# A change to a kernel

A Trainium2 kernel in Tile for eight cores. Each change is traced through the code before it is run; then its result is given, and at the end why.

## The inputs

From the reference program:

~~~python
kernel_name = 'mk_seq_postln_d2_jaxref_r8_e5665c'
~~~

The reference program's inputs, by name, type and shape, before any split over the cores:

~~~text
L0_attn_x: bfloat16 [8, 256, 128]
L0_attn_Wq: bfloat16 [128, 1024]
L0_attn_Wkv: bfloat16 [128, 512]
L0_attn_Wo: bfloat16 [1024, 128]
L0_attn_bo: bfloat16 [128]
L0_ffn_weight: bfloat16 [128, 128]
L0_ffn_bias: bfloat16 [128]
L1_attn_w_in_local: bfloat16 [384, 128]
L1_attn_b_in_local: bfloat16 [384]
L1_attn_w_out_local: bfloat16 [128, 128]
L1_attn_b_out_local: bfloat16 [128]
L1_attn_w_in_global: bfloat16 [384, 128]
L1_attn_b_in_global: bfloat16 [384]
L1_attn_w_out_global: bfloat16 [128, 128]
L1_attn_b_out_global: bfloat16 [128]
L1_ffn_Wr: bfloat16 [128, 8]
L1_ffn_br: bfloat16 [8]
L1_ffn_W1: bfloat16 [8, 128, 256]
L1_ffn_b1: bfloat16 [8, 256]
L1_ffn_W2: bfloat16 [8, 256, 128]
L1_ffn_b2: bfloat16 [8, 128]
~~~

## The kernel

This version passes the check below. Lines that stand in the diff are not repeated here, as marked.

~~~python
from concourse import mybir
# ... lines 2 to 13 stand in the diff
    p = np.arange(128)
    tok = np.arange(256)
    inv = 1.0 / 10000.0 ** (np.arange(0, 64, 2, dtype=np.float32) / np.float32(64))
    ang = (tok[None, :].astype(np.float32) * inv[p % 32][:, None].astype(np.float32)).astype(np.float64)
    cs = np.concatenate([np.cos(ang), np.sin(ang)], 1)
    ident = np.eye(128)
    seg = np.zeros((128, 8))
    for t in range(2):
# ... lines 22 to 54 stand in the diff
            return ps.tile([128, 512 if dt == F32 else 1024], dt, name=name, tag="m", bufs=2)
        def psS(name):
            return ps.tile([128, 1024], F32, name=name, tag="S", bufs=2)
        def psO(name):
            return ps.tile([128, 1024], F32, name=name, tag="O", bufs=1)
# ... lines 60 to 275 stand in the diff
                T.matmul(pl[:, c * 128:(c + 1) * 128], wlT[:, c], x2T[t][:], start=(c == 0), stop=False)
            for c in range(2):
                T.matmul(pl[:, c * 128:(c + 1) * 128], bqm[:, c], e0, start=False, stop=False)
# ... lines 279 to 288 stand in the diff
                bank = (pa if r < 2 else pb)[:, (r % 2) * 512:(r % 2) * 512 + 128]
                for s in range(2):
                    T.matmul(bank[s * 64:(s + 1) * 64], qk[r * 32:(r + 1) * 32, 2, s * 64:(s + 1) * 64],
                             qk[r * 32:(r + 1) * 32, 0:2, s * 64:(s + 1) * 64], start=True, stop=True,
# ... lines 293 to 321 stand in the diff
            T.matmul(pg[:, 0:4], bq[:, 0:128], e0[:, 0:4], start=False, stop=False)
            T.matmul(pg[:, 4:8], wgT[:, 1], mT[:], start=False, stop=False)
# ... lines 324 to 423 stand in the diff
~~~

## The check

Each version is built for the chip and then run in the instruction-level simulator with its race detector on. The run must end, and the outputs must be finite and agree with the reference within bounds. A version can fail by a data race, a semaphore race, a deadlock, NaN or inf, wrong values, a read of memory that it has not written, or a refusal by the build. The simulator fills memory that was never written with NaN and refuses most reads of bytes that still belong to an earlier tile. Tile gives a tile its slot at its first write; tiles of one tag take their slots in the order in which the code first writes them, while other ready work may be reordered; a deadlock over slots is found when the kernel is built. The race detector takes semaphore waits and drains, with what follows from them, as order. Queue order serves between TensorE's matmuls and transposes, except in the row-tile case below; on another engine it does not order a compute instruction's write after an earlier compute instruction's read, whatever the distance. It also counts as data races, when nothing orders them, two engines on one PSUM bank and 32-partition quadrant, reads included; two matmuls from different row tiles of one tiling mode into one bank and quadrant; and two Pool instructions in which different Q7 cores both read or both write the same 16 partitions, the cores being counted from each operand's start partition. A wait on an engine's compute instruction covers its earlier compute instructions. Most reads of SBUF or PSUM bytes last written under another tensor's name are refused, padding included.

## Change 1, to the kernel above

~~~diff
--- before.py
+++ after.py
@@ -2,12 +2,14 @@
 import concourse.bass as bass
 import numpy as np
 import ml_dtypes
+from concourse.replica_groups import logical_to_physical_core_id, CoreAddress, get_dma_mask_from_physical
 F32 = mybir.dt.float32
 F16 = mybir.dt.float16
 BF = mybir.dt.bfloat16
 A = mybir.AluOpType
 AF = mybir.ActivationFunctionType
 AX = mybir.AxisListType
+ET = mybir.EngineType
 def input_shard_spec():
     return {"L0_attn_x": (("core_a", "core_b", "hbm"), None, None)}
 def _consts():
@@ -22,33 +24,32 @@
         for s in range(2):
             seg[s * 64:(s + 1) * 64, t * 4 + t * 2 + s] = 1.0 / 64
     onehot = np.zeros((128, 256))
+    gmask = np.zeros((128, 4))
+    nmask = np.zeros((128, 128))
     for h in range(4):
+        gmask[h * 32:(h + 1) * 32, h] = 1.0
+        nmask[h * 4:(h + 1) * 4, h * 32:(h + 1) * 32] = 1.0
         for i in range(4):
             onehot[h * 4 + i, i * 64:(i + 1) * 64] = 1.0
-    gmask = np.zeros((128, 4))
-    for h in range(4):
-        gmask[h * 32:(h + 1) * 32, h] = 1.0
-    nmask = np.zeros((128, 128))
-    for h in range(4):
-        nmask[h * 4:(h + 1) * 4, h * 32:(h + 1) * 32] = 1.0
-    f16 = np.concatenate([cs, ident, seg, onehot, gmask, nmask], 1).astype(np.float16)
     e0 = np.zeros((128, 128))
     e0[0:2] = 1.0
+    f16 = np.concatenate([ident, seg, onehot, gmask, nmask], 1).astype(np.float16)
     cmask = np.zeros((128, 2, 128))
     cmask[:, 0, :] = ((np.arange(128) // 16) % 2 == 0)[None, :]
     cmask[:, 1, :] = ((np.arange(128) // 16) % 2 == 1)[None, :]
     bf = np.concatenate([ident, e0, cmask.reshape(128, 256)], 1).astype(ml_dtypes.bfloat16)
-    blk = np.zeros((8, 8, 256))
-    for e in range(8):
-        blk[e, e] = -1e30
-    return f16, bf, blk.reshape(8, 2048).astype(ml_dtypes.bfloat16)
+    blk = np.zeros((128, 2, 256))
+    for b in range(4):
+        for el in range(2):
+            blk[32 * b + 2 * b + el, el] = -1e30
+    return cs.astype(np.float16), f16, bf, blk.reshape(128, 512).astype(ml_dtypes.bfloat16)
 def kernel(tc, ins, outs):
     nc = tc.nc
     V, S, G, T, D = nc.vector, nc.scalar, nc.gpsimd, nc.tensor, nc.sync
-    cf, cb, cblk = _consts()
+    ccs, cf, cb, cblk = _consts()
+    d_cs = nc.inline_tensor(ccs, "ccs")
     d_cf, d_cb, d_blk = nc.inline_tensor(cf, "cf16"), nc.inline_tensor(cb, "cbf"), nc.inline_tensor(cblk, "cblk")
     with tc.sbuf_pool(name="sb", bufs=1) as sb, tc.sbuf_pool(name="wk", bufs=2) as wk, tc.psum_pool(name="ps", bufs=2) as ps:
-        S.preload_act_table_set("natural_log_exp_and_others")
         def st(shape, dt, name):
             return sb.tile(shape, dt, name=name)
         def pm(name, dt=F32):
@@ -60,216 +61,279 @@
         x = st([128, 2, 128], BF, "x")
         wkv = st([128, 512], BF, "wkv")
         wq = st([128, 1024], BF, "wq")
+        cst = st([128, 512], F16, "cst")
         kf = st([128, cf.shape[1]], F16, "kf")
         kb = st([128, cb.shape[1]], BF, "kb")
         wo = st([128, 8, 128], BF, "wo")
         wf = st([128, 128], BF, "wf")
         wl = st([128, 3, 128], BF, "wl")
         wg = st([128, 3, 128], BF, "wg")
-        wol = st([128, 128], BF, "wol")
-        wog = st([128, 128], BF, "wog")
+        wol = st([128, 2, 128], BF, "wol")
         wr = st([128, 8], BF, "wr")
         w1 = st([128, 8, 256], BF, "w1")
         w2 = st([128, 8, 2, 128], BF, "w2")
-        brow = st([128, 128 * 9], BF, "brow")
-        bm = st([128, 8, 256], BF, "bm")
+        brow = st([128, 1544], BF, "brow")
+        bm = st([128, 512], BF, "bm")
         b2 = st([128, 128], BF, "b2")
-        V.memset(brow[:], 0.0)
-        G.memset(bm[:], 0.0)
-        G.memset(b2[:], 0.0)
+        fb = st([128, 128], BF, "fb")
         D.dma_start(out=x[:], in_=ins["L0_attn_x"][0].rearrange("(t p) d -> p t d", p=128))
         D.dma_start(out=kb[:], in_=d_cb[:, :])
         D.dma_start(out=wkv[:], in_=ins["L0_attn_Wkv"][:, :])
-        D.dma_start(out=wq[:], in_=ins["L0_attn_Wq"][:, :])
+        D.dma_start(out=cst[:], in_=d_cs[:, :])
+        S.dma_start(out=wq[:], in_=ins["L0_attn_Wq"][:, :])
+        S.preload_act_table_set("natural_log_exp_and_others")
+        D.dma_start(out=wf[:], in_=ins["L0_ffn_weight"][:, :])
         D.dma_start(out=kf[:], in_=d_cf[:, :])
-        D.dma_start(out=wo[:], in_=ins["L0_attn_Wo"].rearrange("(p c) d -> p c d", c=8))
-        D.dma_start(out=wf[:], in_=ins["L0_ffn_weight"][:, :])
+        D.dma_start(out=wo[:], in_=ins["L0_attn_Wo"].rearrange("(c p) d -> p c d", p=128))
         D.dma_start(out=wl[:], in_=ins["L1_attn_w_in_local"].rearrange("(c p) k -> p c k", p=128))
         D.dma_start(out=wg[:], in_=ins["L1_attn_w_in_global"].rearrange("(c p) k -> p c k", p=128))
-        D.dma_start(out=wol[:], in_=ins["L1_attn_w_out_local"][:, :])
-        D.dma_start(out=wog[:], in_=ins["L1_attn_w_out_global"][:, :])
+        D.dma_start(out=wol[:, 0], in_=ins["L1_attn_w_out_local"][:, :])
+        D.dma_start(out=wol[:, 1], in_=ins["L1_attn_w_out_global"][:, :])
         D.dma_start(out=w1[:], in_=ins["L1_ffn_W1"].rearrange("e d h -> d e h"))
         D.dma_start(out=w2[:], in_=ins["L1_ffn_W2"].rearrange("e (p c) d -> p e c d", c=2))
-        BO, BFF, BQL, BVL, BOL, BQG, BR = 0, 128, 256, 512, 640, 768, 1024 + 128
-        brow2 = st([128, 384 + 8], BF, "brow2")
-        V.memset(brow2[:], 0.0)
-        def row(dst, name, lo, hi):
-            G.dma_start(out=dst, in_=ins[name][lo:hi].unsqueeze(0))
-        row(brow[0:1, 0:128], "L0_attn_bo", 0, 128)
-        row(brow[0:1, 128:256], "L0_ffn_bias", 0, 128)
-        row(brow[0:1, 256:384], "L1_attn_b_in_local", 0, 128)
-        row(brow[0:1, 384:512], "L1_attn_b_in_local", 0, 128)
-        row(brow[0:1, 512:640], "L1_attn_b_in_local", 256, 384)
-        row(brow[0:1, 640:768], "L1_attn_b_out_local", 0, 128)
-        row(brow[1:2, 640:768], "L1_attn_b_out_global", 0, 128)
-        row(brow[0:1, 768:1152], "L1_attn_b_in_global", 0, 384)
-        row(brow2[0:1, 0:8], "L1_ffn_br", 0, 8)
+        G.memset(brow[:], 0.0)
+        G.memset(b2[:], 0.0)
+        def row(lo, n, name, src=0, p=0):
+            G.dma_start(out=brow[p:p + 1, lo:lo + n], in_=ins[name][src:src + n].unsqueeze(0))
+        BO, BQL, BVL, BOL, BQG, BR = 0, 128, 384, 512, 640, 1024
+        row(BO, 128, "L0_attn_bo")
+        row(BQL, 128, "L1_attn_b_in_local")
+        row(BQL + 128, 128, "L1_attn_b_in_local")
+        row(BVL, 128, "L1_attn_b_in_local", 256)
+        row(BOL, 128, "L1_attn_b_out_local")
+        row(BOL, 128, "L1_attn_b_out_global", 0, 1)
+        row(BQG, 384, "L1_attn_b_in_global")
+        row(BR, 8, "L1_ffn_br")
+        G.dma_start(out=fb[:], in_=ins["L0_ffn_bias"][:].unsqueeze(0).broadcast_to([128, 128]))
         G.dma_start(out=wr[:], in_=ins["L1_ffn_Wr"][:, :])
-        G.dma_start(out=bm[0:8], in_=d_blk[:, :].rearrange("e (f h) -> e f h", f=8))
-        G.dma_start(out=bm[32:40], in_=ins["L1_ffn_b1"][:, :].unsqueeze(1).broadcast_to([8, 8, 256]))
-        G.dma_start(out=b2[32:40, :], in_=ins["L1_ffn_b2"][:, :])
-        cs = kf[:, 0:512].rearrange("p (c i) -> p c i", c=2)
-        idh = kf[:, 512:640]
-        segm = kf[:, 640:648]
-        oneh = kf[:, 648:904]
-        gmask = kf[:, 904:908]
-        nmask = kf[:, 908:1036]
+        D.dma_start(out=bm[:], in_=d_blk[:, :])
+        for e in range(8):
+            r = 34 * (e // 2) + 8 + e % 2
+            G.dma_start(out=bm[r:r + 1, (e % 2) * 256:(e % 2) * 256 + 256], in_=ins["L1_ffn_b1"][e:e + 1, :])
+        G.dma_start(out=b2[8:16, :], in_=ins["L1_ffn_b2"][:, :])
+        cs = cst[:].rearrange("p (c i) -> p c i", c=2)
+        idh = kf[:, 0:128]
+        segm = kf[:, 128:136]
+        oneh = kf[:, 136:392]
+        gmask = kf[:, 392:396]
+        nmask = kf[:, 396:524]
         idb = kb[:, 0:128]
         e0 = kb[:, 128:256]
         cmask = kb[:, 256:512].rearrange("p (a f) -> p a f", a=2)
-        wkr = st([128, 4, 64], BF, "wkr")
-        wk4 = wkv[:, 0:256].rearrange("p (g f) -> p g f", g=4)
-        G.tensor_scalar(wkr[:, :, 0:32], wk4[:, :, 32:64], -1.0, None, A.mult)
-        G.tensor_copy(wkr[:, :, 32:64], wk4[:, :, 0:32])
         xT = st([128, 256], BF, "xT")
         pxT = pm("pxT", BF)
         for t in range(2):
             T.transpose(pxT[:, t * 128:(t + 1) * 128], x[:, t, :], idb)
         V.tensor_copy(xT[:], pxT[:, 0:256])
-        kt = st([128, 2, 2, 256], F16, "kt")
-        for P in range(2):
-            pk = pm("pk")
-            T.matmul(pk[:, 0:256], wkv[:, P * 128:(P + 1) * 128], xT[:], start=True, stop=False)
-            T.matmul(pk[:, 256:512], wkr[:].rearrange("p g f -> p (g f)")[:, P * 128:(P + 1) * 128], xT[:], start=False, stop=True)
-            t1 = wk.tile([128, 2, 256], F16, name="t1")
-            t2 = wk.tile([128, 2, 256], F16, name="t2")
-            V.tensor_tensor(t1[:], pk[:, 0:256].unsqueeze(1).broadcast_to([128, 2, 256]), cs, A.mult)
-            V.tensor_tensor(t2[:], pk[:, 256:512].unsqueeze(1).broadcast_to([128, 2, 256]), cs, A.mult)
-            V.tensor_tensor(kt[:, P, 0], t1[:, 0], t2[:, 1], A.add)
-            V.tensor_tensor(kt[:, P, 1], t1[:, 1], t2[:, 0], A.subtract)
+        wkr = st([128, 4, 64], BF, "wkr")
+        wk4 = wkv[:, 0:256].rearrange("p (g f) -> p g f", g=4)
+        V.tensor_scalar(wkr[:, :, 0:32], wk4[:, :, 32:64], -1.0, None, A.mult)
+        V.tensor_copy(wkr[:, :, 32:64], wk4[:, :, 0:32])
         wqp = st([128, 2, 4, 2, 64], BF, "wqp")
         for P in range(2):
             V.tensor_copy(wqp[:, P], wq[:, P * 512:(P + 1) * 512].rearrange("p (a m d) -> p m a d", a=2, m=4))
+        kt = st([128, 2, 2, 256], F16, "kt")
         va = st([128, 2, 4, 65], F16, "va")
         G.memset(va[:, :, :, 64:65], 1.0)
+        vl = [st([128, 8, 17], F16, "vl%d" % t) for t in range(2)]
+        vg = st([4, 129], F16, "vg")
+        RMs = [st([128, 4, 32], F16, "RM%d" % t) for t in range(2)]
+        for t in range(2):
+            G.memset(vl[t][:, :, 16:17], 1.0)
+            G.memset(RMs[t][:], 0.0)
+        G.memset(vg[:, 128:129], 1.0)
+        qcs = {}
+        def q_mm(dst, t, P):
+            for m in range(4):
+                T.matmul(dst[:, m * 128:(m + 1) * 128], wqp[:, P, m].rearrange("p a d -> p (a d)"), xT[:, t * 128:(t + 1) * 128], start=(m == 0), stop=(m == 3))
+        def q_evac(src, t, P, eng):
+            q16 = wk.tile([128, 4, 128], F16, name="q16")
+            S.activation(q16[:], src.rearrange("p (m i) -> p m i", m=4), AF.Copy)
+            qc = st([128, 2, 4, 128], F16, "qcs%d%d" % (t, P))
+            for c in range(2):
+                eng.tensor_tensor(qc[:, c], q16[:], cs[:, c, t * 128:(t + 1) * 128].unsqueeze(1).broadcast_to([128, 4, 128]), A.mult)
+            qcs[t, P] = qc
+        def k_evac(src, P):
+            k16 = wk.tile([128, 2, 256], F16, name="k16")
+            S.activation(k16[:].rearrange("p a i -> p (a i)"), src, AF.Copy)
+            t1 = wk.tile([128, 2, 256], F16, name="t1")
+            t2 = wk.tile([128, 2, 256], F16, name="t2")
+            V.tensor_tensor(t1[:], k16[:, 0].unsqueeze(1).broadcast_to([128, 2, 256]), cs, A.mult)
+            V.tensor_tensor(t2[:], k16[:, 1].unsqueeze(1).broadcast_to([128, 2, 256]), cs, A.mult)
+            V.tensor_tensor(kt[:, P, 0], t1[:, 0], t2[:, 1], A.add)
+            V.tensor_tensor(kt[:, P, 1], t1[:, 1], t2[:, 0], A.subtract)
+        pK = psS("pK")
+        pQ = psS("pQ")
+        for P in range(2):
+            T.matmul(pK[:, P * 512:P * 512 + 256], wkv[:, P * 128:(P + 1) * 128], xT[:], start=True, stop=False)
+            T.matmul(pK[:, P * 512 + 256:P * 512 + 512], wkr[:].rearrange("p g f -> p (g f)")[:, P * 128:(P + 1) * 128], xT[:], start=False, stop=True)
+            k_evac(pK[:, P * 512:P * 512 + 512], P)
+            q_mm(pQ[:, P * 512:(P + 1) * 512], 0, P)
+            q_evac(pQ[:, P * 512:(P + 1) * 512], 0, P, V)
+        pv = psO("pv")
         for j in range(2):
-            pv = pm("pv")
-            T.matmul(pv[:, 0:256], xT[:, j * 128:(j + 1) * 128], wkv[:, 256:512], start=True, stop=True)
-            S.activation(va[:, j, :, 0:64], pv[:, 0:256].rearrange("p (g f) -> p g f", g=4), AF.Copy)
-        def transp_w(dst, src, n, name):
-            pw = pm(name, BF)
-            for c in range(n):
-                T.transpose(pw[:, c * 128:(c + 1) * 128], src[:, c, :], idb)
-            V.tensor_copy(dst, pw[:, 0:n * 128].rearrange("p (c k) -> p c k", c=n))
+            T.matmul(pv[:, j * 512:j * 512 + 256], xT[:, j * 128:(j + 1) * 128], wkv[:, 256:512], start=True, stop=True)
+        S.activation(va[:, :, :, 0:64], pv[:].rearrange("p (j f) -> p j f", j=2)[:, :, 0:256].rearrange("p j (g f) -> p j g f", g=4), AF.Copy)
+        O = [st([128, 16, 64], F16, "O%d" % t) for t in range(2)]
+        OT = [st([128, 8, 128], F16, "OT%d" % t) for t in range(2)]
+        Pt, pos = {}, {}
+        def s_exp(t, P, j):
+            pS = psS("pS")
+            qc = qcs[t, P]
+            for c in range(2):
+                for a in range(2):
+                    T.matmul(pS[:, a * 512:(a + 1) * 512], kt[a * 64:(a + 1) * 64, P, c, j * 128:(j + 1) * 128],
+                             qc[a * 64:(a + 1) * 64, c].rearrange("p m i -> p (m i)"), start=(c == 0), stop=(c == 1))
+            pp = wk.tile([128, 2, 4, 128], F16, name="pp%d" % j)
+            S.activation(pp[:].rearrange("p a m i -> p (a m i)"), pS[:], AF.Exp, scale=0.125, bias=-4.0)
+            Pt[t, P, j] = pp
+        def pvm(t, P, j):
+            if j == 0:
+                pos[t, P] = psO("po")
+            po = pos[t, P]
+            for a in range(2):
+                for m in range(4):
+                    o = po[:, a * 512 + m * 65:a * 512 + m * 65 + 65]
+                    T.matmul(o, Pt[t, P, j][:, a, m, :], va[:, j, 2 * P + a, :], start=(m == 0 and j == 0), stop=(m == 3 and j == 1))
+        def norm(t, P):
+            po4 = pos[t, P][:].rearrange("p (a f) -> p a f", a=2)[:, :, 0:260].rearrange("p a (m f) -> p a m f", m=4)
+            rl = wk.tile([128, 2, 4], F32, name="rl")
+            V.reciprocal(rl[:], po4[:, :, :, 64])
+            V.tensor_tensor(O[t][:, 8 * P:8 * P + 8].rearrange("p (a m) f -> p a m f", a=2), po4[:, :, :, 0:64], rl[:].unsqueeze(3).broadcast_to([128, 2, 4, 64]), A.mult)
+        def otr(t, P, eng):
+            pT = pm("pOT", F16)
+            Of = O[t][:].rearrange("p h d -> p (h d)")
+            for c in range(4):
+                T.transpose(pT[:, c * 128:(c + 1) * 128], Of[:, (4 * P + c) * 128:(4 * P + c + 1) * 128], idh)
+            d = OT[t][:, 4 * P:4 * P + 4].rearrange("p c i -> p (c i)")
+            if eng is V:
+                V.tensor_copy(d, pT[:, 0:512])
+            else:
+                S.activation(d, pT[:, 0:512], AF.Copy)
         def quant(dst, xx, tg):
             x3 = xx.rearrange("p (b k) -> p b k", b=4)
             am = wk.tile([128, 4], F32, name="am" + tg)
             V.tensor_reduce(am[:], x3, AX.X, A.max, apply_absolute_value=True)
+            yield
             sc = wk.tile([128, 4], F32, name="sc" + tg)
             V.tensor_scalar(sc[:], am[:], 1.0 / 7.5, 1e-30, A.mult, A.max)
+            yield
             rs = wk.tile([128, 4], F32, name="rs" + tg)
             V.reciprocal(rs[:], sc[:])
+            yield
             xs = wk.tile([128, 4, 32], F32, name="xs" + tg)
             V.tensor_tensor(xs[:], x3, rs[:].unsqueeze(2).broadcast_to([128, 4, 32]), A.mult)
+            yield
             M = wk.tile([128, 4, 32], F32, name="M" + tg)
             V.scalar_tensor_tensor(M[:], xs[:], -1.0, xs[:], A.mult, A.max)
+            yield
             V.tensor_scalar(M[:], M[:], float(1 + 2.0 ** -17), float(2.0 ** 20), A.max, A.mult)
+            yield
             V.tensor_tensor(xs[:], xs[:], M[:], A.add)
+            yield
             V.tensor_tensor(xs[:], xs[:], M[:], A.subtract)
+            yield
             V.tensor_tensor(dst.rearrange("p (b k) -> p b k", b=4), xs[:], sc[:].unsqueeze(2).broadcast_to([128, 4, 32]), A.mult)
         wd = st([128, 128], F16, "wd")
-        quant(wd[:], wf[:], "w")
         wdT = st([128, 128], F16, "wdT")
-        pwd = pm("pwd", F16)
-        T.transpose(pwd[:, 0:128], wd[:], idh)
-        V.tensor_copy(wdT[:], pwd[:, 0:128])
         wlT = st([128, 4, 128], BF, "wlT")
-        pw = pm("pwl", BF)
-        for c in range(3):
-            T.transpose(pw[:, c * 128:(c + 1) * 128], wl[:, c, :], idb)
-        V.tensor_tensor(wlT[:, 0:2], pw[:, 0:128].unsqueeze(1).broadcast_to([128, 2, 128]), cmask, A.mult)
-        V.tensor_copy(wlT[:, 2:4], pw[:, 128:384].rearrange("p (c k) -> p c k", c=2))
-        bq3 = brow[:, 256:512].rearrange("p (a f) -> p a f", a=2)
         bqm = st([128, 2, 128], BF, "bqm")
-        V.tensor_tensor(bqm[:], bq3, cmask, A.mult)
         wgT = st([128, 3, 128], BF, "wgT")
-        transp_w(wgT[:], wg, 3, "pwg")
-        wT2 = st([128, 2, 128], BF, "wT2")
-        pw = pm("pwo", BF)
-        T.transpose(pw[:, 0:128], wol[:], idb)
-        T.transpose(pw[:, 128:256], wog[:], idb)
-        V.tensor_copy(wT2[:], pw[:, 0:256].rearrange("p (c k) -> p c k", c=2))
-        def ln(src, dst32, dst16, tg):
+        wT2 = st([128, 2, 128], F16, "wT2")
+        bolc = st([128, 128], F16, "bolc")
+        fbc = st([128, 128], F32, "fbc")
+        def center(dst, src, n, tg):
+            s1 = wk.tile([128, n], F32, name="cs" + tg)
+            V.tensor_reduce(s1[:], src, AX.X, A.add)
+            yield
+            V.tensor_scalar(s1[:], s1[:], -1.0 / 128, None, A.mult)
+            yield
+            V.tensor_tensor(dst, src, s1[:].unsqueeze(2).broadcast_to([128, n, 128]), A.add)
+            yield
+        def prep():
+            yield from quant(wd[:], wf[:], "w")
+            pw = pm("pwd", F16)
+            T.transpose(pw[:, 0:128], wd[:], idh)
+            yield from center(wdT[:].unsqueeze(1), pw[:, 0:128].unsqueeze(1), 1, "d")
+            yield from center(fbc[:].unsqueeze(1), fb[:].unsqueeze(1), 1, "f")
+            pw = pm("pwl", BF)
+            for c in range(3):
+                T.transpose(pw[:, c * 128:(c + 1) * 128], wl[:, c, :], idb)
+            V.tensor_tensor(wlT[:, 0:2], pw[:, 0:128].unsqueeze(1).broadcast_to([128, 2, 128]), cmask, A.mult)
+            V.tensor_copy(wlT[:, 2:4], pw[:, 128:384].rearrange("p (c k) -> p c k", c=2))
+            V.tensor_tensor(bqm[:], brow[:, BQL:BQL + 256].rearrange("p (a f) -> p a f", a=2), cmask, A.mult)
+            yield
+            pw = pm("pwo", BF)
+            for c in range(2):
+                T.transpose(pw[:, c * 128:(c + 1) * 128], wol[:, c], idb)
+            yield from center(wT2[:], pw[:, 0:256].rearrange("p (c k) -> p c k", c=2), 2, "o")
+            yield from center(bolc[:].unsqueeze(1), brow[:, BOL:BOL + 128].unsqueeze(1), 1, "b")
+            pw = pm("pwg", BF)
+            for c in range(3):
+                T.transpose(pw[:, c * 128:(c + 1) * 128], wg[:, c, :], idb)
+            V.tensor_copy(wgT[:], pw[:, 0:384].rearrange("p (c k) -> p c k", c=3))
+            yield
+        x2 = [st([128, 128], F32, "x2%d" % t) for t in range(2)]
+        x2h = [st([128, 128], F16, "x2h%d" % t) for t in range(2)]
+        x2T = [st([128, 128], F16, "x2T%d" % t) for t in range(2)]
+        oT = [st([128, 128], F16, "oT%d" % t) for t in range(2)]
+        gT = st([128, 256], F16, "gT")
+        def stats(src, tg):
             sts = wk.tile([128, 6], F32, name="st" + tg)
             mv = wk.tile([128, 2], F32, name="mv" + tg)
             V.bn_stats(sts[:], src)
+            yield
             V.bn_aggr(mv[:], sts[:])
+            yield mv
+        def rstd(var, scale, tg):
             rs = wk.tile([128, 2], F32, name="lr" + tg)
-            S.activation(rs[:, 0:1], mv[:, 1:2], AF.Ln, bias=1e-5)
+            S.activation(rs[:, 0:1], var, AF.Ln, bias=1e-5, scale=scale)
             S.activation(rs[:, 1:2], rs[:, 0:1], AF.Exp, scale=-0.5)
-            if dst16 is not None:
-                V.tensor_scalar(dst16, src, mv[:, 0:1], rs[:, 1:2], A.subtract, A.mult)
-            if dst32 is not None:
-                V.tensor_scalar(dst32, src, mv[:, 0:1], rs[:, 1:2], A.subtract, A.mult)
-        x2 = [st([128, 128], F32, "x2%d" % t) for t in range(2)]
-        x2h = [st([128, 128], F16, "x2h%d" % t) for t in range(2)]
-        x2T = [st([128, 128], F16, "x2T%d" % t) for t in range(2)]
-        pmean = None
-        def attn0(t):
-            O = st([128, 16, 64], F16, "O%d" % t)
-            for P in range(2):
-                pq = pm("pq")
-                for m in range(4):
-                    T.matmul(pq[:, m * 128:(m + 1) * 128], wqp[:, P, m].rearrange("p a d -> p (a d)"), xT[:, t * 128:(t + 1) * 128], start=(m == 0), stop=(m == 3))
-                q16 = wk.tile([128, 4, 128], F16, name="q16")
-                S.activation(q16[:], pq[:].rearrange("p (m i) -> p m i", m=4), AF.Copy)
-                qcs = wk.tile([128, 2, 4, 128], F16, name="qcs")
-                V.tensor_tensor(qcs[:], q16[:].unsqueeze(1).broadcast_to([128, 2, 4, 128]),
-                                cs[:, :, t * 128:(t + 1) * 128].unsqueeze(2).broadcast_to([128, 2, 4, 128]), A.mult)
-                po = psO("po")
-                Ps = []
-                for j in range(2):
-                    pS = psS("pS")
-                    for c in range(2):
-                        for a in range(2):
-                            T.matmul(pS[:, a * 512:(a + 1) * 512], kt[a * 64:(a + 1) * 64, P, c, j * 128:(j + 1) * 128],
-                                     qcs[a * 64:(a + 1) * 64, c].rearrange("p m i -> p (m i)"), start=(c == 0), stop=(c == 1))
-                    pp = wk.tile([128, 2, 4, 128], F16, name="pp%d" % j)
-                    S.activation(pp[:].rearrange("p a m i -> p (a m i)"), pS[:], AF.Exp, scale=0.125, bias=-4.0)
-                    Ps.append(pp)
-                for a in range(2):
-                    for m in range(4):
-                        o = po[:, a * 512 + m * 65:a * 512 + m * 65 + 65]
-                        for j in range(2):
-                            T.matmul(o, Ps[j][:, a, m, :], va[:, j, 2 * P + a, :], start=(m == 0 and j == 0), stop=(m == 3 and j == 1))
-                po4 = po[:].rearrange("p (a f) -> p a f", a=2)[:, :, 0:260].rearrange("p a (m f) -> p a m f", m=4)
-                rl = wk.tile([128, 2, 4], F32, name="rl")
-                V.reciprocal(rl[:], po4[:, :, :, 64])
-                for a in range(2):
-                    V.tensor_tensor(O[:, 8 * P + 4 * a:8 * P + 4 * a + 4, :], po4[:, a, :, 0:64], rl[:, a].unsqueeze(2).broadcast_to([128, 4, 64]), A.mult)
-            OT = wk.tile([128, 8, 128], F16, name="OT")
-            pT = pm("pOT", F16)
-            Of = O[:].rearrange("p h d -> p (h d)").rearrange("p (q c) -> p c q", c=8)
-            for c in range(8):
-                T.transpose(pT[:, c * 128:(c + 1) * 128], Of[:, c, :], idh)
-            V.tensor_copy(OT[:, 0:4].rearrange("p c i -> p (c i)"), pT[:, 0:512])
-            S.activation(OT[:, 4:8].rearrange("p c i -> p (c i)"), pT[:, 512:1024], AF.Copy)
+            return rs[:, 1:2]
+        def cstd(r, tg):
+            sq = wk.tile([128, 128], F32, name="sq" + tg)
+            ss = wk.tile([128, 1], F32, name="ss" + tg)
+            V.scalar_tensor_tensor(sq[:], r, 1.0, r, A.mult, A.mult, accum_out=ss[:])
+            return rstd(ss[:], 1.0 / 128, tg)
+        def transp16(dst, src, tg, eng=None):
+            pT = pm("pt" + tg, F16)
+            T.transpose(pT[:, 0:128], src, idh)
+            (eng or V).tensor_copy(dst, pT[:, 0:128])
+        def chain(t):
             pz = pm("pz")
             z = pz[:, 0:128]
             T.matmul(z, xT[:, t * 128:(t + 1) * 128], idb, start=True, stop=False)
             T.matmul(z, e0, brow[:, BO:BO + 128], start=False, stop=False)
             for c in range(8):
-                T.matmul(z, OT[:, c], wo[:, c, :], start=False, stop=(c == 7))
-            x1 = wk.tile([128, 128], F32, name="x1")
-            ln(z, x1[:], None, "1")
-            return x1
-        def ffn0(t, x1):
+                T.matmul(z, OT[t][:, c], wo[:, c, :], start=False, stop=(c == 7))
+            yield
+            for mv in stats(z, "1"):
+                yield
+            zc = wk.tile([128, 128], F32, name="zc")
+            V.tensor_scalar(zc[:], z, mv[:, 0:1], None, A.subtract)
+            r1 = rstd(mv[:, 1:2], 1.0, "1")
+            x1b = wk.tile([128, 128], F32, name="x1b")
+            G.tensor_scalar(x1b[:], zc[:], r1, None, A.mult)
+            G.tensor_tensor(x1b[:], x1b[:], fbc[:], A.add)
+            yield
             xd = wk.tile([128, 128], F16, name="xd")
-            quant(xd[:], x1[:], "x")
-            pT = pm("pxd", F16)
-            T.transpose(pT[:, 0:128], xd[:], idh)
+            yield from quant(xd[:], zc[:], "x")
+            yield
             xdT = wk.tile([128, 128], F16, name="xdT")
-            V.tensor_copy(xdT[:], pT[:, 0:128])
+            transp16(xdT[:], xd[:], "xd")
+            yield
             py = pm("py")
-            y = py[:, 0:128]
-            T.matmul(y, e0, brow[:, BFF:BFF + 128], start=True, stop=False)
-            T.matmul(y, xdT[:], wdT[:], start=False, stop=True)
+            T.matmul(py[:, 0:128], xdT[:], wdT[:], start=True, stop=True)
             r = wk.tile([128, 128], F32, name="r1")
-            V.tensor_tensor(r[:], y, x1[:], A.add)
-            ln(r[:], x2[t][:], x2h[t][:], "2")
-            pT = pm("px2", F16)
-            T.transpose(pT[:, 0:128], x2h[t][:], idh)
-            V.tensor_copy(x2T[t][:], pT[:, 0:128])
+            V.scalar_tensor_tensor(r[:], py[:, 0:128], r1, x1b[:], A.mult, A.add)
+            yield
+            r2 = cstd(r[:], "2")
+            yield
+            V.tensor_scalar(x2h[t][:], r[:], r2, None, A.mult)
+            G.tensor_scalar(x2[t][:], r[:], r2, None, A.mult)
+            yield
+            transp16(x2T[t][:], x2h[t][:], "x2")
+            yield
         def local(t):
             pl = pm("pl")
             for c in range(3):
@@ -279,10 +343,9 @@
             T.matmul(pl[:, 384:512], x2T[t][:], wlT[:, 3], start=False, stop=False)
             T.matmul(pl[:, 384:512], e0, brow[:, BVL:BVL + 128], start=False, stop=True)
             qk = wk.tile([128, 3, 128], F16, name="qk")
-            vl = wk.tile([128, 8, 17], F16, name="vl")
             V.tensor_copy(qk[:], pl[:, 0:384].rearrange("p (c i) -> p c i", c=3))
-            G.memset(vl[:, :, 16:17], 1.0)
-            V.tensor_copy(vl[:, :, 0:16], pl[:, 384:512].rearrange("p (h d) -> p h d", h=8))
+            S.activation(vl[t][:, :, 0:16], pl[:, 384:512].rearrange("p (h d) -> p h d", h=8), AF.Copy)
+            yield
             pp = wk.tile([128, 4, 2, 64], F16, name="ppl")
             pa, pb = psS("pla"), psS("plb")
             for r in range(4):
@@ -293,29 +356,33 @@
                              tile_position=(r * 32, s * 64))
             for i, b in enumerate((pa, pb)):
                 S.activation(pp[:, 2 * i:2 * i + 2].rearrange("p r e i -> p r (e i)"), b[:].rearrange("p (r f) -> p r f", r=2)[:, :, 0:128], AF.Exp, scale=0.25, bias=-4.0)
+            yield
             po = psO("plo")
             o = wk.tile([128, 8, 16], F16, name="ol")
             rl = wk.tile([128, 8], F32, name="rll")
+            bs = []
             for s in range(2):
                 b = po[s * 64:(s + 1) * 64, s * 512:s * 512 + 136]
                 for h in range(8):
-                    T.matmul(b[:, h * 17:(h + 1) * 17], pp[s * 64:(s + 1) * 64, h // 2, h % 2, :], vl[s * 64:(s + 1) * 64, h, :], start=(h == 0), stop=(h == 7), tile_position=(s * 64, s * 64))
-                b3 = b.rearrange("p (h f) -> p h f", h=8)
-                V.reciprocal(rl[s * 64:(s + 1) * 64], b3[:, :, 16])
-                V.tensor_tensor(o[s * 64:(s + 1) * 64], b3[:, :, 0:16], rl[s * 64:(s + 1) * 64].unsqueeze(2).broadcast_to([64, 8, 16]), A.mult)
-            pT = pm("polT", F16)
-            T.transpose(pT[:, 0:128], o[:].rearrange("p h d -> p (h d)"), idh)
-            oT = st([128, 128], F16, "oT%d" % t)
-            V.tensor_copy(oT[:], pT[:, 0:128])
-            return oT
+                    T.matmul(b[:, h * 17:(h + 1) * 17], pp[s * 64:(s + 1) * 64, h // 2, h % 2, :], vl[t][s * 64:(s + 1) * 64, h, :], start=(h == 0), stop=(h == 7), tile_position=(s * 64, s * 64))
+                bs.append(b.rearrange("p (h f) -> p h f", h=8))
+            yield
+            for s in range(2):
+                V.reciprocal(rl[s * 64:(s + 1) * 64], bs[s][:, :, 16])
+            for s in range(2):
+                V.tensor_tensor(o[s * 64:(s + 1) * 64], bs[s][:, :, 0:16], rl[s * 64:(s + 1) * 64].unsqueeze(2).broadcast_to([64, 8, 16]), A.mult)
+            yield
+            transp16(oT[t][:], o[:].rearrange("p h d -> p (h d)"), "ol")
+            yield
         def glob():
             pg = pm("pg")
             for t in range(2):
                 T.matmul(pg[:, 0:4], x2h[t][:], segm[:, t * 4:(t + 1) * 4], start=(t == 0), stop=(t == 1))
             mT = st([128, 4], F16, "mT")
-            V.tensor_copy(mT[:], pg[:, 0:4])
+            S.activation(mT[:], pg[:, 0:4], AF.Copy)
+            yield
             pg = pm("pg2")
-            bq = brow[:, 768:1152]
+            bq = brow[:, BQG:BQG + 384]
             T.matmul(pg[:, 0:4], wgT[:, 0], mT[:], start=True, stop=False)
             T.matmul(pg[0:4, 128:256], mT[:], wgT[:, 2], start=False, stop=False)
             T.matmul(pg[0:4, 128:256], e0[:, 0:4], bq[:, 256:384], start=False, stop=False)
@@ -324,100 +391,185 @@
             T.matmul(pg[:, 4:8], bq[:, 128:256], e0[:, 0:4], start=False, stop=True)
             Qg = st([128, 4, 4], F16, "Qg")
             kg = st([128, 4], F16, "kg")
-            vg = st([4, 129], F16, "vg")
-            G.memset(vg[:, 128:129], 1.0)
             V.tensor_tensor(Qg[:], pg[:, 0:4].unsqueeze(1).broadcast_to([128, 4, 4]), gmask.unsqueeze(2).broadcast_to([128, 4, 4]), A.mult)
-            V.tensor_copy(kg[:], pg[:, 4:8])
-            V.tensor_copy(vg[:, 0:128], pg[0:4, 128:256])
+            S.activation(kg[:], pg[:, 4:8], AF.Copy)
+            S.activation(vg[:, 0:128], pg[0:4, 128:256], AF.Copy)
+            yield
             pg = pm("pg3")
             T.matmul(pg[0:4, 0:16], kg[:], Qg[:].rearrange("p h i -> p (h i)"), start=True, stop=True)
             Pg = st([4, 16], F16, "Pg")
             S.activation(Pg[:], pg[0:4, 0:16], AF.Exp, scale=float(1 / np.sqrt(32)))
+            yield
             pg = pm("pg4")
             T.matmul(pg[0:16, 0:129], Pg[:], vg[:], start=True, stop=True)
             rg = st([16, 1], F32, "rg")
             V.reciprocal(rg[:], pg[0:16, 128:129])
             og = st([16, 128], F16, "og")
             V.scalar_tensor_tensor(og[:], pg[0:16, 0:128], rg[:], nmask[0:16], A.mult, A.mult)
+            yield
             pg = pm("pg5")
             T.matmul(pg[:, 0:256], og[:], oneh[0:16, :], start=True, stop=True)
-            gT = st([128, 256], F16, "gT")
-            V.tensor_copy(gT[:], pg[:, 0:256])
-            return gT
-        def l1out(t, oT, gT):
+            S.activation(gT[:], pg[:, 0:256], AF.Copy)
+            yield
+        res = [st([128, 128], BF, "res%d" % t) for t in range(2)]
+        def tail(t):
             py = pm("pl1")
             y = py[:, 0:128]
-            T.matmul(y, e0, brow[:, BOL:BOL + 128], start=True, stop=False)
-            T.matmul(y, oT[:], wT2[:, 0], start=False, stop=False)
+            T.matmul(y, e0, bolc[:], start=True, stop=False)
+            T.matmul(y, oT[t][:], wT2[:, 0], start=False, stop=False)
             T.matmul(y, gT[:, t * 128:(t + 1) * 128], wT2[:, 1], start=False, stop=True)
             r = wk.tile([128, 128], F32, name="r2")
             V.tensor_tensor(r[:], y, x2[t][:], A.add)
-            x3 = st([128, 128], F32, "x3%d" % t)
+            yield
+            rs = cstd(r[:], "3")
+            yield
             x3h = wk.tile([128, 128], F16, name="x3h")
-            ln(r[:], x3[:], x3h[:], "3")
-            pT = pm("px3", F16)
-            T.transpose(pT[:, 0:128], x3h[:], idh)
+            V.tensor_scalar(x3h[:], r[:], rs, None, A.mult)
+            x3 = wk.tile([128, 128], F32, name="x3")
+            G.tensor_scalar(x3[:], r[:], rs, None, A.mult)
+            yield
             x3T = wk.tile([128, 128], F16, name="x3T")
-            V.tensor_copy(x3T[:], pT[:, 0:128])
-            return x3, x3T
-        res = st([128, 2, 128], BF, "res")
-        def moe(t, x3, x3T):
+            transp16(x3T[:], x3h[:], "x3")
+            yield
             pr = pm("pr")
             lg = pr[:, 0:8]
-            T.matmul(lg, e0, brow2[:, 0:8], start=True, stop=False)
+            T.matmul(lg, e0, brow[:, BR:BR + 8], start=True, stop=False)
             T.matmul(lg, x3T[:], wr[:], start=False, stop=True)
+            hb = [psS("ph") for i in range(2)]
+            bank = lambda b: hb[b // 2][:, (b % 2) * 512:(b % 2) * 512 + 512]
+            for b in range(4):
+                for k in range(4):
+                    e, c = 2 * b + k // 2, k % 2
+                    w1v = w1[:, e].rearrange("p (q c) -> p c q", c=2)[:, c]
+                    T.matmul(bank(b)[:, k * 128:(k + 1) * 128], w1v, x3T[:], start=(k == 0), stop=False)
             nm = wk.tile([128, 1], F32, name="nm")
             V.tensor_reduce(nm[:], lg, AX.X, A.max, negate=True)
-            RM = wk.tile([128, 128], F16, name="RM")
-            G.memset(RM[:], 0.0)
-            V.tensor_scalar(RM[:, 32:40], lg, nm[:], 0.0, A.add, A.is_ge)
-            V.tensor_scalar(RM[:, 0:8], lg, nm[:], 0.0, A.add, A.is_lt)
+            yield
+            RM = RMs[t]
+            lgb = lg.unsqueeze(1).broadcast_to([128, 4, 8])
+            V.tensor_scalar(RM[:, :, 0:8], lgb, nm[:], 0.0, A.add, A.is_lt)
+            V.tensor_scalar(RM[:, :, 8:16], lgb, nm[:], 0.0, A.add, A.is_ge)
             ex = wk.tile([128, 8], F32, name="ex")
             sm = wk.tile([128, 1], F32, name="sm")
             S.activation(ex[:], lg, AF.Exp, bias=nm[:], accum_out=sm[:])
+            yield
+            R = wk.tile([128, 128], F16, name="R")
+            transp16(R[:], RM[:].rearrange("p g e -> p (g e)"), "R")
+            yield
+            for k in range(4):
+                for b in range(4):
+                    bmv = bm[32 * b:32 * b + 32, (k // 2) * 256:(k // 2) * 256 + 256].rearrange("p (q c) -> p c q", c=2)[:, k % 2]
+                    T.matmul(bank(b)[:, k * 128:(k + 1) * 128], bmv, R[32 * b:32 * b + 32, :], start=False, stop=(k == 3))
             mp = wk.tile([128, 1], F32, name="mp")
             V.reciprocal(mp[:], sm[:])
-            pR = pm("pR", F16)
-            T.transpose(pR[:, 0:128], RM[:], idh)
-            R = wk.tile([128, 128], F16, name="R")
-            V.tensor_copy(R[:], pR[:, 0:128])
-            hs = []
-            for half in range(2):
-                ph = psS("ph")
-                for b in range(2):
-                    for e2 in range(2):
-                        for c in range(2):
-                            e = half * 4 + b * 2 + e2
-                            o = ph[:, b * 512 + e2 * 256 + c * 128: b * 512 + e2 * 256 + c * 128 + 128]
-                            w1v = w1[:, e].rearrange("p (q c) -> p c q", c=2)[:, c]
-                            bmv = bm[:, e].rearrange("p (q c) -> p c q", c=2)[:, c]
-                            T.matmul(o, w1v, x3T[:], start=(e2 == 0 and c == 0), stop=False)
-                            T.matmul(o, bmv, R[:], start=False, stop=(e2 == 1 and c == 1))
-                h = wk.tile([128, 8, 128], F16, name="h%d" % half)
-                S.activation(h[:, 0:4].rearrange("p e i -> p (e i)"), ph[:, 0:512], AF.Relu)
-                V.tensor_scalar(h[:, 4:8].rearrange("p e i -> p (e i)"), ph[:, 512:1024], 0.0, None, A.max)
-                hs.append(h)
+            h = wk.tile([128, 4, 4, 128], F16, name="h")
+            for b in range(4):
+                d = h[:, b].rearrange("p k i -> p (k i)")
+                if b % 2 == 0:
+                    S.activation(d, bank(b), AF.Relu)
+                else:
+                    V.tensor_scalar(d, bank(b), 0.0, None, A.max)
+            yield
             py = pm("pmy")
             y = py[:, 0:128]
             T.matmul(y, R[:], b2[:], start=True, stop=False)
-            for e in range(8):
-                for c in range(2):
-                    T.matmul(y, hs[e // 4][:, (e % 4) * 2 + c], w2[:, e, c, :], start=False, stop=(e == 7 and c == 1))
+            for b in range(4):
+                for k in range(4):
+                    T.matmul(y, h[:, b, k], w2[:, 2 * b + k // 2, k % 2, :], start=False, stop=(b == 3 and k == 3))
             r = wk.tile([128, 128], F32, name="r3")
             V.scalar_tensor_tensor(r[:], y, mp[:], x3[:], A.mult, A.add)
-            ln(r[:], res[:, t, :], None, "4")
-        oTs = []
-        for t in range(2):
-            x1 = attn0(t)
-            ffn0(t, x1)
-            oTs.append(local(t))
-        gT = glob()
-        for t in range(2):
-            x3, x3T = l1out(t, oTs[t], gT)
-            moe(t, x3, x3T)
-        every = st([128, 8, 256], BF, "every")
-        with tc.collective(replica_groups=[list(range(8))], shared_outs=[every[:]], sems=1) as cc:
-            (recv,) = cc.sems
-            cc.remote_dma_broadcast_einops(every[:], res[:].rearrange("p t d -> p (t d)"), remote_sem=recv, repeat="R p f -> S p R f")
-            cc.wait_inc(recv, 16, acquire=[every[:]])
-        D.dma_start(out=outs[0].rearrange("r (t p) d -> p r t d", p=128), in_=every[:].rearrange("p r (t d) -> p r t d", t=2))
+            yield
+            for mv in stats(r[:], "4"):
+                yield
+            rs = rstd(mv[:, 1:2], 1.0, "4")
+            yield
+            V.tensor_scalar(res[t][:], r[:], mv[:, 0:1], rs, A.subtract, A.mult)
+            yield
+        def run(*gens):
+            live = list(gens)
+            while live:
+                for g in list(live):
+                    try:
+                        next(g)
+                    except StopIteration:
+                        live.remove(g)
+        def piece(*fs):
+            for f in fs:
+                f()
+                yield
+        pr = prep()
+        def adv(g, n):
+            for _ in range(n):
+                next(g, None)
+        s_exp(0, 0, 0)
+        s_exp(0, 0, 1)
+        pq = pm("pq")
+        q_mm(pq, 1, 0)
+        q_evac(pq[:], 1, 0, G)
+        s_exp(0, 1, 0)
+        pvm(0, 0, 0)
+        adv(pr, 4)
+        s_exp(0, 1, 1)
+        pvm(0, 0, 1)
+        norm(0, 0)
+        pq = pm("pq")
+        q_mm(pq, 1, 1)
+        q_evac(pq[:], 1, 1, G)
+        adv(pr, 6)
+        s_exp(1, 0, 0)
+        pvm(0, 1, 0)
+        otr(0, 0, V)
+        s_exp(1, 0, 1)
+        pvm(0, 1, 1)
+        norm(0, 1)
+        otr(0, 1, V)
+        chA = chain(0)
+        adv(chA, 4)
+        adv(pr, 5)
+        def attnB():
+            s_exp(1, 1, 0)
+            yield
+            pvm(1, 0, 0)
+            yield
+            s_exp(1, 1, 1)
+            yield
+            pvm(1, 0, 1)
+            yield
+            norm(1, 0)
+            yield
+            otr(1, 0, S)
+            yield
+            pvm(1, 1, 0)
+            yield
+            pvm(1, 1, 1)
+            yield
+            norm(1, 1)
+            yield
+            otr(1, 1, S)
+            yield
+        run(attnB(), chA)
+        run(pr)
+        run(chain(1), local(0))
+        run(local(1), glob())
+        run(tail(0), tail(1))
+        every = [st([128, 8, 128], BF, "every%d" % t) for t in range(2)]
+        outv = outs[0].rearrange("r (t p) d -> p r t d", p=128)
+        def info(a, b):
+            sp, dp = logical_to_physical_core_id(a, 0), logical_to_physical_core_id(b, 0)
+            pe = CoreAddress.from_physical(dp)
+            return pe.pnc, pe.rid, get_dma_mask_from_physical(sp, dp)
+        with tc.collective(replica_groups=[list(range(8))], shared_outs=[e[:] for e in every], sems=2) as cc:
+            for arm in tc.SwitchCoreId([ET.Pool, ET.SP], n=128):
+                r = arm.logical % 8
+                base = arm.logical - r
+                if r == 0:
+                    cc.wait_entry_barrier(synchronizes=[])
+                for t in range(2):
+                    if r != 0:
+                        pnc, rid, mask = info(arm.logical, base)
+                        cc.remote_dma(every[t][:, r, :], res[t][:], remote_sem=cc.sems[t], pid=pnc, routing_id=rid, dma_engine_mask=mask)
+                    else:
+                        tot = sum(bin(info(base + k, base)[2]).count("1") for k in range(1, 8))
+                        D.dma_start(out=outv[:, 0, t], in_=res[t][:])
+                        cc.wait_inc(cc.sems[t], tot, acquire=[every[t][:]])
+                        D.dma_start(out=outv[:, 1:8, t], in_=every[t][:, 1:8])
~~~

### Trace

1. The diff, hunk by hunk.
 - Imports: core-id helpers and `ET`.
 - `_consts`: `cs` becomes its own array; `blk` becomes [128, 2, 256], stored as [128, 512].
 - Loads: new `cst`, `fb`, two-part `wol`, one `brow` of 1544 columns, `bm` [128, 512], `b2` rows 8:16.
 - Attention: `s_exp`, `pvm`, `norm`, `otr` over PSUM tags S (2), O (1), m (2), with `pp0`/`pp1` in `wk`.
 - Weight preparation: generator `prep`, writing `wd`, `wdT`, `fbc`, `wlT`, `bqm`, `wT2`, `bolc`, `wgT`.
 - `chain`, `local`, `glob`, `tail` become generators.
 - Driver: `run`, `adv`, hand-placed advances, then `tail(0)` beside `tail(1)`.
 - Collective: broadcast replaced by sends to rank 0, two semaphores.

2. MoE mask rows. `blk[32 * b + 2 * b + el, el] = -1e30`: b=0 gives rows 0,1; b=2 gives 68,69; b=3 gives 102,103. `RM` puts `is_lt` of expert e at columns 32g+e, so after the transpose group 3 has experts 6,7 at rows 102,103. The bias row is `34 * (e // 2) + 8 + e % 2`: e=0 gives 8, e=5 gives 77 (64+8+5), e=7 gives 111 (96+8+7). `is_ge` stands at 32g+8+e, the same rows. `b2[8:16]` meets group 0's `is_ge` rows, and its other rows are zeroed. The indices agree.

3. Who writes `bm` and `RM`? `D.dma_start(out=bm[:], in_=d_blk[:, :])` covers all 128×512, and the row loads follow it in the code. `G.memset(RMs[t][:], 0.0)` covers columns 16:32 of each group. Both are fully written.

4. Output layout of attention. `wo` is now `(c p) d -> p c d`, and `otr` takes contiguous 128-column chunks of `O` (`(4 * P + c) * 128`). Feature c*128+p meets weight row c*128+p. Consistent.

5. Can `tail(0)` and `tail(1)` deadlock on tag S? Each takes two `ph` tiles, and there are two slots. In round 5 `tail(0)` fills both, and `tail(1)`'s first w1 matmul must await their release by the relus of `tail(0)` in round 8. Those relus need `R` of t=0, hence `ptR` of t=0 on tag m. Order on m: pr0, pr1, ptR0, ptR1, pmy0, pmy1. pr0 is released after `RM` and `ex`; pr1 needs only `x3T` of t=1. None of these before pmy1 waits on `ph` of t=1, so the graph has no cycle, given that other ready work may be reordered.

6. Slots of `pp0`, two in number. Writes come in the order (0,0), (0,1), (1,0), (1,1). Before `s_exp(1, 0, 0)` the code has `pvm(0, 0, 0)`, the last reader of the first; before `s_exp(1, 1, 0)` it has `pvm(0, 1, 0)`. `pp1` goes the same way. Tag O: `norm(0, 0)` precedes `pvm(0, 1, 0)`, and `norm(1, 0)` precedes `pvm(1, 1, 0)`. Closed.

7. The generators hand data to each other through the code order of their pieces. Is each weight written before its consumer is traced? Count `prep`'s yields. `quant` yields after `am`, `sc`, `rs`, `xs`, first `M`, second `M`, add, subtract: 8. Its last multiply writes `wd` without a yield. The transpose into `pwd` follows, and `center` for `wdT` yields after reduce (9), scale (10) and add (11). `center(fbc[:].unsqueeze(1), fb[:].unsqueeze(1), 1, "f")` yields after reduce (12), scale (13) and add (14). So `wdT` is written in advance 11 and `fbc` in advance 14. The wl piece ends at 15.

8. Count the advances in the driver: `adv(pr, 4)`, then `adv(pr, 6)`: 10 in all. Next come `otr(0, 1, V)`, `chA = chain(0)`, `adv(chA, 4)`, and only after that `adv(pr, 5)`, which brings the total to 15. At `adv(chA, 4)`, `prep` rests after the scale of `s1` for `wdT`; neither `wdT` nor `fbc` has been written.

9. What do the four advances of `chain(0)` contain?
 - Advance 1: `pz` matmuls, up to the first `yield`.
 - Advance 2: `V.bn_stats`, which yields None, then the loop body's `yield`.
 - Advance 3: `V.bn_aggr`, which yields `mv`, then the body's `yield`.
 - Advance 4: `stats` is exhausted, so the loop ends; then `zc`, `rstd`, `G.tensor_scalar(x1b[:], zc[:], r1, None, A.mult)` and `G.tensor_tensor(x1b[:], x1b[:], fbc[:], A.add)`, then `yield`.
 The read of `fbc` lies in advance 4.

10. Does anything else write `fbc` earlier? The name occurs at `fbc = st([128, 128], F32, "fbc")`, which only declares it, in the `center` call, and in this read. The DMA with `broadcast_to([128, 128])` writes `fb`, another tile. No memset covers `fbc`. The read is therefore issued with no earlier write in the code; `prep`'s write four advances later is a write after that read, so dependency tracking cannot make the read wait for it. Four more advances of `prep` would have been needed before it.

11. Is `wdT` hit too? `chain(0)` uses it after all of `quant`, inside `run(attnB(), chA)`, when `prep` stands at 15. That is after advance 11, so it is in order. `wlT`, `bqm`, `wT2`, `bolc` and `wgT` are read after `run(pr)`. `chain(1)` reads `fbc` after `run(pr)` as well. The fault is confined to `chain(0)`.

12. The collective, briefly. The count `tot` sums the mask bits of the seven senders, and each half has its own `cc.sems[t]`. The helpers' bodies do not stand in the printed lines. Nothing here precedes the `fbc` read.

13. Forecast. The slot plan, mask rows and layouts trace clean. One fault is certain on every schedule: `chain(0)` adds `fbc` when `prep` has been advanced 10 times and `fbc` is written only in the 14th. The tile has no written bytes under its name at that read, so a refusal of an unwritten read is expected first; NaN through `x1b` would only be its later symptom.

Verdict before the run: it reads memory that it has not written, or goes out of bounds (chance of passing: 3 in 100).

### Result

The version read memory that it had not written, or went out of bounds.

~~~text
concourse.bass_interp.WorkerFailure: Worker process crashed during simulation: 1 (exit code 1), 2 (exit code 1), 3 (exit code 1), 4 (exit code 1), 5 (exit code 1), 6 (exit code 1), 7 (exit code 1), 8 (exit code 1)
Worker 1 raised RuntimeError: Attempt to read data for sbuf tensor fbc_237 (id: 55) accessed memory that's uninitialized
(The other workers' errors are in this exception's `raised`, and on stderr.)
~~~

## Trying a fix

Steps 7 to 10 found this. The message names `fbc_237` (id 55), raised by worker 1: the tile `chain(0)` adds in its fourth advance, with `prep` at 10 of the 14 advances needed. The four missing advances must precede `adv(chA, 4)`; placed before `otr`, they also finish with `pwd`.

~~~diff
--- before.py
+++ after.py
@@ -516,5 +516,5 @@
         q_mm(pq, 1, 1)
         q_evac(pq[:], 1, 1, G)
-        adv(pr, 6)
+        adv(pr, 10)
         s_exp(1, 0, 0)
         pvm(0, 1, 0)
@@ -526,5 +526,5 @@
         chA = chain(0)
         adv(chA, 4)
-        adv(pr, 5)
+        adv(pr, 1)
         def attnB():
             s_exp(1, 1, 0)
~~~

With 4 + 10 advances, `wdT` and `fbc` are written before `chain(0)` is traced, so its read waits for the write. The total stays 15, and `pwd` is now read to the end before the `pOT` tiles of tag m. No tile is added. The remaining risk is a fault the crash hid, most likely in the collective: only rank 0 writes outputs, and the sends rest on helper masks whose bodies are not printed. Chance of passing: 68 in 100.

The patched version passed the check.

The run bears out the cause: with the advances moved, the check passes and `fbc` is written before `chain(0)` reads it; the patched version was not run on a chip. The patch cures the fault and keeps the whole change; only four steps of `prep` are traced earlier. Putting `adv(pr, 5)` before `adv(chA, 4)` would also order them (not run). The hunk `adv(pr, 1)` only keeps the total, and no run tested it alone.

## Why change 1 failed

The rule is that in straight-line code Tile's own dependency tracking runs only from earlier traced accesses, so it cannot make a read wait for a write traced later.

The kernel before the change had no `fbc`: the bias `L0_ffn_bias` entered `py` through a matmul on `brow`. On a chip the add would take whatever bytes lay in that slot, so nothing in the code makes the FFN bias of token tile 0 right (not run).

The trace in hindsight. Steps 7 to 9 decided it, and recounted they agree with the code. Step 10's search for another writer also holds.

The crash came during simulation, so the build, where a deadlock over slots is found, had ended without one, as step 5 says. The first result does not reach the collective of step 12, whose helper bodies are left out. The patched version keeps those lines unchanged and passes, which settles the collective for the simulator only. The trace named no second fault, and none showed in the patched version.

To carry over. When straight-line code is split into generators stepped by hand-placed counts, count the yields up to each write and compare them with the advances made before each consumer is traced, since Tile cannot order a read after a write that is traced later.
